# A change to a kernel

A Trainium2 kernel in raw Bass. Each change is traced through the code before it is run; then its result is given, and at the end why.

## The inputs

From the reference program:

~~~python
kernel_name = 'mk_hybrid_d1_jaxref_r8_817ec0'
~~~

The reference program's inputs, by name, type and shape:

~~~text
L0_attn_a_data: float32 [2, 512, 512]
L0_attn_a_mask: int32 [512, 512]
L0_attn_a_weight: float32 [512, 512]
L0_attn_a_bias: float32 [512]
L0_attn_b_in_proj_w: float32 [18560, 512]
L0_attn_b_conv_w: float32 [10240, 1, 4]
L0_attn_b_conv_b: float32 [10240]
L0_attn_b_dt_bias: float32 [128]
L0_attn_b_A_log: float32 [128]
L0_attn_b_D: float32 [128]
L0_attn_b_norm_w: float32 [8192]
L0_attn_b_out_proj_w: float32 [512, 8192]
L0_ffn_gate_w: int32 [512, 1792]
L0_ffn_gate_z: int32 [4, 1792]
L0_ffn_gate_s: float32 [4, 1792]
L0_ffn_up_w: int32 [512, 1792]
L0_ffn_up_z: int32 [4, 1792]
L0_ffn_up_s: float32 [4, 1792]
L0_ffn_down_w: int32 [1792, 512]
L0_ffn_down_z: int32 [14, 512]
L0_ffn_down_s: float32 [14, 512]
~~~

## The kernel

This version passes the check below. Parts that the changes do not touch are left out, as marked.

~~~python
from contextlib import ExitStack
import concourse.bass as bass
from concourse import mybir
P = 128
F32 = mybir.dt.float32
F32R = mybir.dt.float32r
BF16 = mybir.dt.bfloat16
I32 = mybir.dt.int32
ALU = mybir.AluOpType
ACT = mybir.ActivationFunctionType
AX_X = mybir.AxisListType.X
B, S, D = 2, 512, 512
T = B * S // P
KT = D // P
LN_EPS = 1e-5
BLK = 32
I = 1792
IT = I // P
PAIRS = IT // 2
GU = 2 * KT * P
H, HD, NS, CS = 128, 64, 128, 128
G = 8
INNER = H * HD
# ... lines 24 to 26 left out
CPB = S // CS
HG = H // G
PAD = TAPS - 1
QG = HG // 2
PAIR = 2 * HD
JP = INNER // PAIR
K = B * JP
OFFC = CPB - 1
HALF = 4
TPS = CPB // HALF
PASSES = ((0, 0), (0, 1), (1, 0))
def build(nc, x_in, mask_t, wa_t, bias_a, w_in, conv_w, conv_b, dt_bias, a_log, d_res, norm_w, w_out,
          gu_w, gu_z, gu_s, dn_w, dn_z, dn_s, x_mid, e_t, a_parts, out):
    with ExitStack() as ctx:
        def sem(name):
            return ctx.enter_context(nc.semaphore(name))
        def scope():
            inner = ExitStack()
            def sb(name, shape, dt=F32):
                return inner.enter_context(nc.sbuf_tensor(name, shape, dt))
            return inner, sb
        def banks(name):
            inner = ExitStack()
            return inner, [inner.enter_context(nc.psum_tensor(f"{name}{i}", [P, 512], F32)) for i in range(8)]
        banks_ctx, bank = banks("bank")
        ident = ctx.enter_context(nc.sbuf_tensor("ident", [P, P], F32))
        tri = ctx.enter_context(nc.sbuf_tensor("tri", [P, P], F32))
        ones = ctx.enter_context(nc.sbuf_tensor("ones", [P, P], F32))
# ... lines 55 to 72 stand in the diff
                    feed(t)
                nc.vector.bn_stats(n.stats[:, t], n.x[:, t]).then_inc(n.stats_done, 1)
            dve.wait_ge(n.stats_done, 6 * i + 2)
            for t in (2 * i, 2 * i + 1):
                nc.vector.bn_aggr(n.mv[:, t], n.stats[:, t]).then_inc(n.stats_done, 1)
            dve.wait_ge(n.stats_done, 6 * i + 4)
            nc.vector.tensor_scalar(n.rstd[:, 2 * i:2 * i + 2], n.mv[:, 2 * i:2 * i + 2, 1], LN_EPS, None, ALU.add)\
                .then_inc(n.stats_done, 1)
        def norm_root(act, n, i):
            act.wait_ge(n.stats_done, 6 * i + 5)
            nc.scalar.activation(n.rstd[:, 2 * i:2 * i + 2], n.rstd[:, 2 * i:2 * i + 2], ACT.Sqrt)\
                .then_inc(n.std_done, 1)
# ... lines 85 to 90 stand in the diff
                wait.wait_ge(n.turned, t - 1)
            api.tensor_scalar(n.xn[:, t % 2], n.x[:, t], n.mv[:, t, 0:1], n.rstd[:, t:t + 1],
                              ALU.subtract, ALU.mult).then_inc(n.xn_done, 1)
        def norm_turn(pe, n, t):
            pe.wait_ge(n.xn_done, t + 1)
# ... lines 96 to 131 stand in the diff
                self.dn_f = sb(name + "_dn_f", [P, D])
                self.dn = sb(name + "_dn", [P, 2, 2, D], F32R)
# ... lines 134 to 138 left out
            def load_gu(self, sp, p, j):
                def row(a):
                    return a[bass.ds(2 * p + j, 1)]
                sp.dma_start(self.gu_q[j][:], row(gu_w).rearrange("o p c -> p (o c)")).then_inc(self.gu_loaded[j], 16)
                sp.dma_start(self.gu_zr[j][:], row(gu_z).to_broadcast([P, GU])).then_inc(self.gu_loaded[j], 16)
                sp.dma_start(self.gu_sr[j][:], row(gu_s).to_broadcast([P, GU])).then_inc(self.gu_loaded[j], 16)
            def load_dn(self, sp, p, j):
                def row(a):
                    return a[bass.ds(2 * p + j, 1)]
                sp.dma_start(self.dn_q[:, j], row(dn_w).rearrange("o p c -> p (o c)")).then_inc(self.dn_loaded[j], 16)
                sp.dma_start(self.dn_zr[:, j], row(dn_z).to_broadcast([P, D])).then_inc(self.dn_loaded[j], 16)
                sp.dma_start(self.dn_sr[:, j], row(dn_s).to_broadcast([P, D])).then_inc(self.dn_loaded[j], 16)
        def ffn(name, tiles, dst, lead, also_load=None, also_after=None):
            xr, n, lnt = tiles.xr, tiles.n, tiles.lnt
            gu_q, gu_zr, gu_sr, gu_f, gu = tiles.gu_q, tiles.gu_zr, tiles.gu_sr, tiles.gu_f, tiles.gu
# ... lines 154 to 159 left out
            dn_hi, dn_lo = sem(name + "_dn_hi"), sem(name + "_dn_lo")
# ... lines 161 to 167 stand in the diff
                    body(p, False)
                body(PAIRS - 1, True)
            with nc.Block() as block:
                @block.sync
                def _(sp):
# ... lines 173 to 187 left out
                    def deq_gu(p, j):
                        dve.wait_ge(gu_loaded[j], 48 * p + 48)
                        nc.vector.tensor_tensor(gu_q[j][:].bitcast(F32), gu_q[j][:], gu_zr[j][:], ALU.subtract)\
                            .then_inc(gu_sub, 1)
                        dve.wait_ge(gu_sub, 2 * p + (j + 1))
                        if not (isinstance(p, int) and p == 0 and j == 0):
                            dve.wait_ge(gu_lo, 2 * p + j)
                        nc.vector.tensor_tensor(gu_f[:], gu_q[j][:].bitcast(F32), gu_sr[j][:], ALU.mult)\
                            .then_inc(gu_deq, 1)
# ... lines 197 to 258 left out
                    def high_gu(p, j):
                        act.wait_ge(gu_deq, 2 * p + (j + 1))
                        if not (isinstance(p, int) and p == 0):
                            act.wait_ge(u_mm, 4 * p + (2 * j - 2))
                        nc.scalar.activation(gu[:, j, 0], gu_f[:], ACT.Copy).then_inc(gu_hi, 1)
# ... lines 264 to 294 left out
                def _(pe):
                    def body(p, last, first=False):
# ... lines 297 to 315 left out
                        for t in range(T):
# ... lines 317 to 320 left out
                            for i, (j, (a, b)) in enumerate((j, ab) for j in range(2) for ab in PASSES):
                                mm = nc.tensor.matmul(dn_bank[t % 4][:], h[:, j, a, t * P:(t + 1) * P], dn[:, j, b],
# ... lines 323 to 327 left out
                        body(p, False)
# ... lines 329 to 335 stand in the diff
        bias_sb = sb("bias_sb", [P, D])
        rowsum = sb("rowsum", [P, KT * (D // BLK)])
        block_on = sb("block_on", [P, KT * (D // BLK)])
        scope_a.close()
        early, sb = scope()
        wdt_raw = sb("wdt_raw", [P, KT * P])
        cw = sb("cw", [P, CONV // P, TAPS])
        cb = sb("cb", [P, CONV // P])
        nw = sb("nw", [P, JP])
        d_col = sb("d_col", [P, JP])
        dtb_col = sb("dtb_col", [P, 1])
        m_stats = sb("m_stats", [P, T, 6])
        w_raw = sb("w_raw", [P, NR, KT * P])
        w_sb = sb("w_sb", [P, WR, 2, KT * P], F32R)
        m_w, m_stats_done = sem("m_weights_loaded"), sem("m_stats_done")
        w_loaded = [sem(f"w_loaded{j}") for j in range(NR)]
        def load_early(sp):
# ... lines 353 to 355 left out
            sp.dma_start(d_col[:], d_res).then_inc(m_w, 16)
            sp.dma_start(dtb_col[:], dt_bias.rearrange("o h -> h o")).then_inc(m_w, 16)
            sp.dma_start(wdt_raw[:], w_in[DT_T]).then_inc(m_w, 16)
            sp.dma_start(w_raw[:, 0], w_in[B_T]).then_inc(w_loaded[0], 16)
# ... lines 360 to 366 stand in the diff
        class Mixing:
# ... lines 368 to 371 left out
            mm, biased, res = sem("a_mm"), sem("a_biased"), sem("a_res")
            NB = D // BLK
            def sync(self, sp, tiles):
                x_tiles = x_in.rearrange("(t p) d -> p t d", p=P)
                sp.dma_start(mask_sb[:], mask_t).then_inc(self.mask_loaded, 16)
                sp.dma_start(xr[:, 0:4], x_tiles[:, 0:4]).then_inc(self.loaded[0], 16)
                sp.dma_start(wa_raw[:], wa_t).then_inc(self.w_loaded, 16)
                sp.dma_start(xr[:, 4:8], x_tiles[:, 4:8]).then_inc(self.loaded[1], 16)
                sp.dma_start(bias_sb[:], bias_a.to_broadcast([P, D])).then_inc(self.biased_in, 16)
                for j in range(2):
                    tiles.load_gu(sp, 0, j)
                    tiles.load_dn(sp, 0, j)
# ... lines 384 to 451 left out
                def feed(t):
                    dve.wait_ge(self.mm, t + 1)
                    dve.wait_ge(self.biased, t + 1)
                    nc.vector.tensor_tensor(xr[:, t], xr[:, t], bank[t % 4][:], ALU.add).then_inc(self.res, 1)
                    dve.wait_ge(self.res, t + 1)
# ... lines 457 to 526 left out
            def tensor_between(self, pe, n):
                norm_turn(pe, n, 6)
                norm_turn(pe, n, 7)
                pe.wait_ge(self.res, T)
# ... lines 531 to 533 left out
        acc = xr
        scope_s, sb = scope()
        lnt = sb("m_lnt", [P, 2, KT, T * P], F32R)
# ... lines 537 to 540 left out
        psum = ExitStack()
        RING = [psum.enter_context(nc.psum_tensor(f"ring{i}", [P, 512], F32)) for i in range(3)]
        ARG = psum.enter_context(nc.psum_tensor("arg", [P, 2, S], F32))
        XT = psum.enter_context(nc.psum_tensor("xt", [P, S], F32))
        ST = psum.enter_context(nc.psum_tensor("st", [P, S], F32))
        YT = psum.enter_context(nc.psum_tensor("yt", [P, S], F32))
# ... lines 547 to 561 left out
        m_rstd = sbp("m_rstd", [P, T])
# ... lines 563 to 576 left out
        scope_p.close()
        wo_raw = sb("wo_raw", [P, 2, D])
        wo = sb("wo", [P, WOR, 2, D], F32R)
# ... lines 580 to 595 stand in the diff
        scratch_stored = sem("scratch_stored")
# ... lines 597 to 601 left out
        prj_mm, tap_done, conv_part, conv_done = sem("prj_mm"), sem("tap_done"), sem("conv_part"), sem("conv_done")
        silu_x, silu_z, silu_bc = sem("silu_x"), sem("silu_z"), sem("silu_bc")
        gram_mm, btok_mm, gt_done, btok_done = sem("gram_mm"), sem("btok_mm"), sem("gt_done"), sem("btok_done")
        arg_mm, arg_clamped, exp_done, em_done = sem("arg_mm"), sem("arg_clamped"), sem("exp_done"), sem("em_done")
        xt_mm, xdt_done, xdec_done = sem("xt_mm"), sem("xdt_done"), sem("xdec_done")
        st_mm, st_part, st_done, ce_done = sem("st_mm"), sem("st_part"), sem("st_done"), sem("ce_done")
        yt_mm, y_done, y2_done, ysq_done = sem("yt_mm"), sem("y_done"), sem("y2_done"), sem("ysq_done")
        yg_done, yg_hi, yg_lo = sem("yg_done"), sem("yg_hi"), sem("yg_lo")
        out_mm, acc_done = sem("out_mm"), sem("acc_done")
        NG = K // QG
        def need(eng, s, n):
            if n > 0:
                eng.wait_ge(s, n)
# ... lines 615 to 630 left out
        UNIT = {}
        CONVED = {}
        RINGED = {}
# ... lines 634 to 640 left out
        def gram_in(k):
            if k < 0:
                return [0]
            n, q = k // QG + 1, k % QG
            return [n] if q == 5 and n < NG else []
        STEPS = K + 1 + HALF
        for k in range(-1, STEPS):
# ... lines 648 to 653 left out
            grams = [("gram", 0), ("btok", 0)] if k < 0 else []
# ... lines 655 to 660 stand in the diff
            return XT if n else ring_bank(("gram", n))
        def btok_bank(n):
            return ST if n else ring_bank(("btok", n))
# ... lines 664 to 668 left out
        def unit_batch(unit):
            kind, i = unit
# ... lines 671 to 679 stand in the diff
                        if u < NR:
# ... lines 681 to 711 left out
                for k in range(K + 1):
                    load_units(k + 1)
                    if k + 1 < K:
# ... lines 715 to 725 stand in the diff
                        return
                    kind, i = RING_AT[at]
# ... lines 728 to 825 left out
                def project_out(i, t):
                    dst = ring_bank(("out", (i, t)))
                    ring_free(("out", (i, t)))
                    pe.wait_ge(yg_lo, HALF * (i + 1))
                    pe.wait_ge(wo_lo, HALF * (i + 1))
                    for m, (j, (yp, wp)) in enumerate((j, ab) for j in range(HALF * i, HALF * (i + 1))
                                                      for ab in PASSES):
# ... lines 833 to 838 stand in the diff
                        pe.wait_ge(m_lo, t - 5)
                    for k in range(KT):
                        mm = nc.tensor.transpose(LN_BANK[t][:, k * P:(k + 1) * P], m_xn[:, t % 4, k * P:(k + 1) * P],
                                                 ident[:])
                    mm.then_inc(m_turned, 1)
                def project_dt(b):
                    pe.wait_ge(m_lo, 4 * b + 4)
                    pe.wait_ge(wdt_lo, 1)
                    for i, (k, (wp, xp)) in enumerate((k, ab) for k in range(KT) for ab in PASSES):
                        mm = nc.tensor.matmul(ARG[:, b], wdt[:, wp, k * P:(k + 1) * P], lnt[:, xp, k, b * S:(b + 1) * S],
# ... lines 849 to 855 stand in the diff
                            mm = nc.tensor.transpose((XT, ST)[b][:, c * H:(c + 1) * H], dt_h[:, at:at + CS], ident[:])
                        mm.then_inc(dtt_mm, 1)
                def cumulate():
                    for b in range(B):
                        pe.wait_ge(adt_done, b + 1)
                        for c in range(CPB):
                            mm = nc.tensor.matmul(ARG[:, b, c * CS:(c + 1) * CS], a_dt[:, b, c * H:(c + 1) * H], tri[:],
# ... lines 863 to 897 left out
                for k in range(STEPS):
                    if 0 < k < K - 1:
                        project(("x", k + 1))
                    if 1 <= k <= K:
                        outputs(k - 1)
# ... lines 903 to 922 stand in the diff
                    need(act, prj_mm, u - WR + 1)
# ... lines 924 to 947 left out
                def copy_btok(n):
                    act.wait_ge(btok_mm, n + 1)
                    need(act, st_mm, QG * (n - 1))
                    nc.scalar.activation(b_tok[:, n % 2], btok_bank(n)[:, 0:OFFC * NS], ACT.Copy)\
                        .then_inc(btok_done, 1)
# ... lines 953 to 961 left out
                def y_high(k):
                    act.wait_ge(yg_done, k + 1)
                    if k >= OR:
                        act.wait_ge(out_mm, CPB * ((k - OR) // HALF + 1))
                    nc.scalar.activation(ygs[:, k % OR, 0], sz[:, k % 3], ACT.Copy).then_inc(yg_hi, 1)
                def wo_high(j):
                    act.wait_ge(wo_loaded[j % 2], 16 * (j // 2 + 1))
# ... lines 969 to 985 stand in the diff
                nc.scalar.activation(a_neg[:], a_neg[:], ACT.Exp).then_inc(softplus, 1)
# ... lines 987 to 993 stand in the diff
                tap(("c", 0))
                w_high(("x", 1))
                tap(("x", 0))
                for b in range(B):
                    act.wait_ge(cum_mm, b + 1)
                    nc.scalar.activation(cum[:, b * CPB:(b + 1) * CPB].rearrange("p c l -> p (c l)"), ARG[:, b], ACT.Copy)                        .then_inc(cum_done, 1)
# ... lines 1000 to 1011 stand in the diff
# ... lines 1012 to 1014 left out
                copy_btok(0)
                for b in range(B):
# ... lines 1017 to 1023 stand in the diff
                    for j in wo_of(k):
                        wo_high(j)
                    if 0 < k < K - 1:
                        tap(("x", k + 1))
                    for unit in ahead[1:2]:
# ... lines 1029 to 1036 stand in the diff
                    if k + 1 < K:
# ... lines 1038 to 1041 left out
                    for unit in bc_units(k):
# ... lines 1043 to 1050 stand in the diff
                    dst = xc[:, i % 3] if kind == "x" else bc[:, i % 2, "bc".index(kind)]
                    src = ring_bank(unit)
# ... lines 1053 to 1061 left out
                def mask_gram(n):
                    dve.wait_ge(gram_mm, n + 1)
                    nc.vector.tensor_tensor(
                        gt[:, n % 2].rearrange("p (c l) -> p c l", l=CS),
                        gram_bank(n)[:].rearrange("p (c l) -> p c l", l=CS),
                        tri[:].rearrange("p (o l) -> p o l", o=1).to_broadcast([P, CPB, CS]),
                        ALU.mult).then_inc(gt_done, 1)
# ... lines 1069 to 1131 left out
                def accumulate(i, t):
                    at = batch(HALF * i) * CPB + t
                    dve.wait_ge(out_mm, CPB * i + t + 1)
                    if i > 0:
                        dve.wait_ge(acc_done, CPB * (i - 1) + t + 1)
                    if HALF * i % JP == 0:
                        nc.vector.tensor_copy(acc[:, at], ring_bank(("out", (i, t)))[:]).then_inc(acc_done, 1)
# ... lines 1139 to 1145 stand in the diff
                                            lnt[:, 0, :, t * P:(t + 1) * P].bitcast(F32), ALU.subtract).then_inc(m_lo, 1)
                dve.wait_ge(m_stats_done, T)
                for t in range(T):
# ... lines 1149 to 1155 stand in the diff
                    if t >= 4:
                        dve.wait_ge(m_turned, t - 3)
# ... lines 1158 to 1166 stand in the diff
                        .then_inc(pre_done, 1)
                dve.wait_ge(pre_done, B)
# ... lines 1169 to 1177 stand in the diff
                        out=a_dt[:, b].rearrange("p (c h) -> p c h", h=H),
                        in0=(XT, ST)[b][:].rearrange("p (c h) -> p c h", h=H), scalar=-1.0,
                        in1=a_neg[:].rearrange("p (o h) -> p o h", o=1).to_broadcast([P, CPB, H]),
                        op0=ALU.mult, op1=ALU.mult).then_inc(adt_done, 1)
                for b in range(B):
                    nc.vector.tensor_copy(dt_q[:, b * JP:(b + 1) * JP],
                                          (XT, ST)[b][:].rearrange("p (c j h) -> p j c h", c=CPB, h=2)).then_inc(adt_done, 1)
# ... lines 1185 to 1207 stand in the diff
                        conv(("x", k + 1))
                    if k < K:
                        scale_x(k)
                    if 1 <= k <= K:
# ... lines 1212 to 1224 stand in the diff
                    nc.gpsimd.tensor_tensor(w_sb[:, u % WR, 1], w_raw[:, u % NR], w_sb[:, u % WR, 0].bitcast(F32),
                                            ALU.subtract).then_inc(w_lo, 1)
# ... lines 1227 to 1230 left out
                def sum_squares(k):
                    part = ysq[:, batch(k) * S:(batch(k) + 1) * S]
# ... lines 1233 to 1245 left out
                nc.gpsimd.tensor_tensor(wdt[:, 1], wdt_raw[:], wdt[:, 0].bitcast(F32), ALU.subtract).then_inc(wdt_lo, 1)
                w_low(("b", 0))
                w_low(("c", 0))
                w_low(("x", 0))
# ... lines 1250 to 1256 stand in the diff
                pool.wait_ge(cum_exp, 2)
                nc.gpsimd.tensor_tensor(dec_h[:], diff[:].rearrange("p c l -> p (c l)"), dt_h[:], ALU.mult)\
                    .then_inc(dec_done, 1)
                w_low(("z", 1))
                for k in range(STEPS):
# ... lines 1262 to 1268 left out
                    if 1 <= k <= K:
# ... lines 1270 to 1337 stand in the diff
def kernel(**inputs):
# ... lines 1339 to 1343 left out
    def tiles(a, n):
# ... lines 1345 to 1375 left out
    x_mid = nc.dram_tensor("x_mid", (B * S, D), F32, kind="Internal").ap()
# ... lines 1377 to 1382 left out
~~~

## The check

Each version is built for the chip and then run in the instruction-level simulator with its race detector on. The run must end, and the outputs must be finite and agree with the reference within bounds. A version can fail by a data race, a semaphore race, a deadlock, NaN or inf, wrong values, a read of memory that it has not written, or a refusal by the build. The simulator fills memory that was never written with NaN and refuses most reads of bytes that still belong to an earlier tile.

## Change 1, to the kernel above

~~~diff
--- before.py
+++ after.py
@@ -55,18 +55,19 @@
         consts_zero = sem("consts_zero")
         consts_ready = sem("consts_ready")
         class Norm:
-            def __init__(self, name, sb, x):
-                self.x, self.lnt = x, None
+            def __init__(self, name, sb, x, banks):
+                self.x, self.lnt, self.xn, self.banks = x, None, None, banks
                 self.stats = sb(name + "_stats", [P, T, 6])
                 self.mv = sb(name + "_mv", [P, T, 2])
                 self.rstd = sb(name + "_rstd", [P, T])
-                self.xn = sb(name + "_xn", [P, 2, D])
+                self.shift = sb(name + "_shift", [P, T])
                 self.stats_done = sem(name + "_stats_done")
                 self.std_done = sem(name + "_std_done")
                 self.xn_done = sem(name + "_xn_done")
                 self.turned = sem(name + "_turned")
                 self.hi_done = sem(name + "_hi_done")
                 self.lo_done = sem(name + "_lo_done")
+                self.shift_done = sem(name + "_shift_done") if banks is None else None
         def norm_stats(dve, n, i, feed=None):
             for t in (2 * i, 2 * i + 1):
                 if feed:
@@ -85,6 +86,17 @@
         def norm_inverse(dve, n, i):
             dve.wait_ge(n.std_done, i + 1)
             nc.vector.reciprocal(n.rstd[:, 2 * i:2 * i + 2], n.rstd[:, 2 * i:2 * i + 2]).then_inc(n.stats_done, 1)
+        def norm_shift(dve, n, i):
+            dve.wait_ge(n.stats_done, 6 * i + 6)
+            nc.vector.scalar_tensor_tensor(out=n.shift[:, 2 * i:2 * i + 2], in0=n.mv[:, 2 * i:2 * i + 2, 0], scalar=-1.0,
+                                           in1=n.rstd[:, 2 * i:2 * i + 2], op0=ALU.mult, op1=ALU.mult)\
+                .then_inc(n.shift_done, 1)
+        def norm_center_act(act, n, t):
+            act.wait_ge(n.shift_done, t // 2 + 1)
+            if t >= 2:
+                act.wait_ge(n.turned, t - 1)
+            nc.scalar.activation(n.xn[:, t % 2], n.x[:, t], ACT.Identity, bias=n.shift[:, t:t + 1],
+                                 scale=n.rstd[:, t:t + 1]).then_inc(n.xn_done, 1)
         def norm_center(wait, api, n, t):
             wait.wait_ge(n.stats_done, 6 * (t // 2) + 6)
             if t >= 2:
@@ -96,36 +108,44 @@
             if t >= 4:
                 pe.wait_ge(n.lo_done, t - 3)
             for k in range(KT):
-                last = nc.tensor.transpose(bank[4 + t % 4][:, k * P:(k + 1) * P],
+                last = nc.tensor.transpose(n.banks[t % 4][:, k * P:(k + 1) * P],
                                            n.xn[:, t % 2, k * P:(k + 1) * P], ident[:])
             last.then_inc(n.turned, 1)
         def norm_high(act, n, t):
             act.wait_ge(n.turned, t + 1)
             nc.scalar.activation(n.lnt[:, 0, :, t * P:(t + 1) * P],
-                                 bank[4 + t % 4][:].rearrange("p (k c) -> p k c", k=KT),
+                                 n.banks[t % 4][:].rearrange("p (k c) -> p k c", k=KT),
                                  ACT.Copy).then_inc(n.hi_done, 1)
         def norm_low(dve, n, t):
             dve.wait_ge(n.hi_done, t + 1)
             nc.vector.tensor_tensor(n.lnt[:, 1, :, t * P:(t + 1) * P],
-                                    bank[4 + t % 4][:].rearrange("p (k c) -> p k c", k=KT),
+                                    n.banks[t % 4][:].rearrange("p (k c) -> p k c", k=KT),
                                     n.lnt[:, 0, :, t * P:(t + 1) * P].bitcast(F32),
                                     ALU.subtract).then_inc(n.lo_done, 1)
         x_sb_ctx = ExitStack()
         xr = x_sb_ctx.enter_context(nc.sbuf_tensor("xr", [P, T, D], F32))
         ysq = x_sb_ctx.enter_context(nc.sbuf_tensor("ysq", [P, B * S], F32))
         eps_row = x_sb_ctx.enter_context(nc.sbuf_tensor("eps_row", [P, T], F32))
+        x_row = x_sb_ctx.enter_context(nc.sbuf_tensor("x_row", [P, D], F32))
+        def sb_x(name, shape, dt=F32):
+            return x_sb_ctx.enter_context(nc.sbuf_tensor(name, shape, dt))
+        n2 = Norm("n2", sb_x, xr, None)
         class FfnTiles:
-            def __init__(self, name, xr, with_residual):
+            def __init__(self, name, xr, banks, norm=None):
                 self.scope, sb = scope()
-                self.xr = xr
-                self.n = Norm(name + "_n", sb, xr)
-                self.gu_q = [sb(f"{name}_gu_q{j}", [P, GU], I32) for j in range(2)]
-                self.gu_zr = [sb(f"{name}_gu_zr{j}", [P, GU], I32) for j in range(2)]
-                self.gu_sr = [sb(f"{name}_gu_sr{j}", [P, GU]) for j in range(2)]
-                self.x_end = sb(name + "_x_end", [P, T, D]) if with_residual else None
+                self.xr, self.banks = xr, banks
+                self.n = norm or Norm(name + "_n", sb, xr, banks[4:8])
+                self.gu_q = [sb(name + "_gu_q0", [P, GU], I32)]
+                self.gu_zr = [sb(name + "_gu_zr0", [P, GU], I32)]
+                self.gu_sr = [sb(name + "_gu_sr0", [P, GU])]
+                self.gu_f = sb(name + "_gu_f", [P, GU])
+                self.x_end = sb(name + "_x_end", [P, CPB, D]) if norm else None
+                self.n.xn = sb(name + "_xn", [P, 2, D])
                 self.n.lnt = self.lnt = sb(name + "_lnt", [P, 2, KT, T * P], F32R)
-                self.gu_f = sb(name + "_gu_f", [P, GU])
                 self.gu = sb(name + "_gu", [P, 2, 2, GU], F32R)
+                self.gu_q.append(sb(name + "_gu_q1", [P, GU], I32))
+                self.gu_zr.append(sb(name + "_gu_zr1", [P, GU], I32))
+                self.gu_sr.append(sb(name + "_gu_sr1", [P, GU]))
                 self.dn_q = sb(name + "_dn_q", [P, 2, D], I32)
                 self.dn_zr = sb(name + "_dn_zr", [P, 2, D], I32)
                 self.dn_sr = sb(name + "_dn_sr", [P, 2, D])
@@ -161,7 +181,7 @@
             g_mm, u_mm, silu_done = sem(name + "_g_mm"), sem(name + "_u_mm"), sem(name + "_silu_done")
             hf_done, h_hi, h_lo = sem(name + "_hf_done"), sem(name + "_h_hi"), sem(name + "_h_lo")
             dn_mm, res_done, stored = sem(name + "_dn_mm"), sem(name + "_res_done"), sem(name + "_stored")
-            g_bank, u_bank, dn_bank = bank[0:2], bank[2:4], bank[4:8]
+            g_bank, u_bank, dn_bank = tiles.banks[0:2], tiles.banks[2:4], tiles.banks[4:8]
             TOK = T * P // 2
             def loops(eng, body):
                 with eng.Fori(0, PAIRS - 1) as p:
@@ -329,7 +349,8 @@
                     body(PAIRS - 1, True)
         NR, WR, WOR, OR = 2, 4, 2 * HALF - 1, 2 * HALF
         scope_a, sb = scope()
-        na = Norm("na", sb, xr)
+        na = Norm("na", sb, xr, bank[4:8])
+        na.xn = sb("na_xn", [P, 2, D])
         blocks = sb("blocks", [P, P])
         mask_sb = sb("mask_sb", [P, KT, D], I32)
         wa_raw = sb("wa_raw", [P, KT, D])
@@ -360,7 +381,7 @@
             sp.dma_start(w_raw[:, 1], w_in[C_T]).then_inc(w_loaded[1], 16)
         def mixer_stats(t):
             nc.vector.bn_stats(m_stats[:, t], xr[:, t]).then_inc(m_stats_done, 1)
-        f1 = FfnTiles("f1", xr, False)
+        f1 = FfnTiles("f1", xr, bank)
         na.lnt = f1.lnt
         scope_w, sb = scope()
         wa = sb("wa", [P, 2, KT, D], F32R)
@@ -580,16 +601,13 @@
         ygs = sb("ygs", [P, OR, 2, S], F32R)
         scope_s.close()
         early.close()
-        f2 = FfnTiles("f2", acc, True)
-        e_x = sem("e_x_loaded")
         LN_BANK = [XT, ST, YT] + RING + [XT, ST]
-        m_root = sem("m_root")
         m_xn_done, m_turned, m_hi, m_lo = sem("m_xn_done"), sem("m_turned"), sem("m_hi"), sem("m_lo")
         a_in, wdt_hi, wdt_lo = sem("a_log_loaded"), sem("wdt_hi"), sem("wdt_lo")
         dt_mm, pre_done = sem("dt_mm"), sem("pre_done")
-        softplus, dt_done, dtt_mm = sem("softplus"), sem("dt_done"), sem("dtt_mm")
+        softplus, dtt_mm = sem("softplus"), sem("dtt_mm")
         adt_done, cum_mm, cum_done = sem("adt_done"), sem("cum_mm"), sem("cum_done")
-        diff_done, cum_exp, dec_done = sem("diff_done"), sem("cum_exp"), sem("dec_done")
+        cum_exp, dec_done = sem("cum_exp"), sem("dec_done")
         dect_mm, decq_done = sem("dect_mm"), sem("decq_done")
         diag_done, last_mm, last_done = sem("diag_done"), sem("last_mm"), sem("last_done")
         parts_done, rest_done = sem("parts_done"), sem("rest_done")
@@ -655,6 +673,15 @@
             for banked in made[:first] + grams + made[first:] + [("out", it) for it in out_tiles(k)]:
                 RINGED[banked] = len(RINGED)
         RING_AT = sorted(RINGED, key=RINGED.get)
+        psum.close()
+        banks_ctx, bank_e = banks("bank_e")
+        last = RINGED["out", (K // HALF - 1, CPB - 1)] % 3
+        n2.banks = bank_e[4:8]
+        f2 = FfnTiles("f2", acc, [bank_e[i] for i in ((last + 1) % 3, last, (last + 2) % 3, 3, 4, 5, 6, 7)], n2)
+        e_x, x_row_in = sem("e_x_loaded"), sem("x_row_in")
+        ssq_mm, mean_done, root_done = sem("ssq_mm"), sem("mean_done"), sem("root_done")
+        factor_done, end_done = sem("factor_done"), sem("end_done")
+        SUM_AT, END_AT, END_STEP = JP + 6, JP + 12, 6
         def ring_bank(banked):
             return RING[RINGED[banked] % 3]
         def gram_bank(n):
@@ -671,9 +698,8 @@
             return i // G if kind in "bc" else batch(i)
         def wo_of(k):
             return [k - 2] if 2 <= k <= K + 1 else []
-        with nc.Block() as block:
-            @block.sync
-            def _(sp):
+        class Mixer:
+            def sync(self, sp, tiles):
                 def load_units(k):
                     for unit in units_of(k):
                         u = UNIT[unit]
@@ -715,11 +741,18 @@
                         load_args(k + 1)
                     if k >= 1:
                         load_out(k - 1)
+                    for t in range(CPB):
+                        if k == END_AT - 4 + END_STEP * t:
+                            need(sp, end_done, t)
+                            sp.dma_start(x_row[:], x_mid[t * P:(t + 1) * P, :]).then_inc(x_row_in, 16)
                 sp.wait_ge(prj_mm, NU)
-                f2.load_gu(sp, 0, 0)
-                sp.dma_start(f2.x_end[:], x_mid.rearrange("(t p) d -> p t d", p=P)).then_inc(e_x, 16)
-            @block.tensor
-            def _(pe):
+                tiles.load_gu(sp, 0, 0)
+                sp.dma_start(tiles.x_end[:], x_mid.rearrange("(t p) d -> p t d", p=P)[:, CPB:T]).then_inc(e_x, 16)
+                sp.wait_ge(yg_lo, K)
+                tiles.load_gu(sp, 0, 1)
+                for j in range(2):
+                    tiles.load_dn(sp, 0, j)
+            def tensor(self, pe, n):
                 def ring_free(banked):
                     at = RINGED[banked] - 3
                     if at < 0:
@@ -833,6 +866,18 @@
                         mm = nc.tensor.matmul(dst[:], ygs[:, j % OR, yp, t * P:(t + 1) * P], wo[:, j % WOR, wp],
                                               start=(m == 0), stop=(m == 3 * HALF - 1))
                     mm.then_inc(out_mm, 1)
+                def square_sums(b):
+                    pe.wait_ge(ysq_done, JP * (b + 1))
+                    if b == 0:
+                        pe.wait_ge(st_done, SUM_AT)
+                        dst = ST[:, OFFC * PAIR:OFFC * PAIR + CPB]
+                    else:
+                        pe.wait_ge(em_done, K)
+                        dst = ARG[:, 0, 0:CPB]
+                    for t in range(CPB):
+                        at = b * S + t * P
+                        mm = nc.tensor.matmul(dst[:, t:t + 1], ysq[:, at:at + P], ones[:, 0:1], start=True, stop=True)
+                    mm.then_inc(ssq_mm, 1)
                 def turn_norm(t):
                     pe.wait_ge(m_xn_done, t + 1)
                     if t >= 6:
@@ -849,7 +894,7 @@
                                               start=(i == 0), stop=(i == 3 * KT - 1))
                     mm.then_inc(dt_mm, 1)
                 def turn_dt():
-                    pe.wait_ge(dt_done, 1)
+                    pe.wait_ge(pre_done, B + 2)
                     for b in range(B):
                         for c in range(CPB):
                             at = b * S + c * CS
@@ -903,20 +948,40 @@
                     if k < K:
                         arguments(k)
                         turn_x(k)
-                    for n in gram_in(k):
-                        turn_b(n)
+                    for g in gram_in(k):
+                        turn_b(g)
                     if k + 1 < K:
                         project(("z", k + 1))
                     for unit in bc_units(k):
                         project(unit)
                     for i, t in out_tiles(k):
                         project_out(i, t)
-                    for n in gram_in(k):
-                        gram(n)
+                    for g in gram_in(k):
+                        gram(g)
+                    if k == SUM_AT:
+                        square_sums(0)
                     if k < K:
                         states(k)
-            @block.scalar
-            def _(act):
+                    if k == K + 1:
+                        pe.wait_ge(em_done, K)
+                        norm_turn(pe, n, 0)
+                        pe.wait_ge(xdt_done, K)
+                        norm_turn(pe, n, 1)
+                        square_sums(1)
+                    if k == K + 2:
+                        pe.wait_ge(st_done, K)
+                        norm_turn(pe, n, 2)
+                        pe.wait_ge(y_done, K)
+                        norm_turn(pe, n, 3)
+                norm_turn(pe, n, 4)
+                norm_turn(pe, n, 5)
+                pe.wait_ge(mean_done, B)
+                pe.wait_ge(acc_done, CPB * (K // HALF) - 1)
+            def tensor_between(self, pe, n):
+                norm_turn(pe, n, 6)
+                norm_turn(pe, n, 7)
+                pe.wait_ge(acc_done, CPB * (K // HALF))
+            def scalar(self, act, n, high_gu):
                 def w_high(unit):
                     u = UNIT[unit]
                     act.wait_ge(w_loaded[u % NR], 16 * (u // NR + 1))
@@ -969,17 +1034,17 @@
                     if j >= WOR:
                         act.wait_ge(out_mm, CPB * ((j - WOR) // HALF + 1))
                     nc.scalar.activation(wo[:, j % WOR, 0], wo_raw[:, j % 2], ACT.Copy).then_inc(wo_hi, 1)
-                def norm_high(t):
+                def mixer_norm_high(t):
                     act.wait_ge(m_turned, t + 1)
                     nc.scalar.activation(lnt[:, 0, :, t * P:(t + 1) * P],
                                          LN_BANK[t][:].rearrange("p (k c) -> p k c", k=KT), ACT.Copy).then_inc(m_hi, 1)
                 act.wait_ge(m_w, 96)
                 nc.scalar.activation(wdt[:, 0], wdt_raw[:], ACT.Copy).then_inc(wdt_hi, 1)
                 act.wait_ge(m_stats_done, 2 * T + 1)
-                nc.scalar.activation(m_rstd[:], m_rstd[:], ACT.Sqrt).then_inc(m_root, 1)
+                nc.scalar.activation(m_rstd[:], m_rstd[:], ACT.Sqrt).then_inc(softplus, 1)
                 w_high(("b", 0))
                 for t in range(T):
-                    norm_high(t)
+                    mixer_norm_high(t)
                     if t == 1:
                         w_high(("c", 0))
                 act.wait_ge(a_in, 16)
@@ -987,7 +1052,7 @@
                 w_high(("x", 0))
                 act.wait_ge(pre_done, B + 1)
                 nc.scalar.activation(low[:], low[:], ACT.Exp).then_inc(softplus, 1)
-                act.wait_ge(softplus, 2)
+                act.wait_ge(softplus, 3)
                 nc.scalar.activation(low[:], low[:], ACT.Ln, bias=1.0).then_inc(softplus, 1)
                 tap(("b", 0))
                 w_high(("z", 0))
@@ -1000,12 +1065,12 @@
                 act.wait_ge(cum_done, B)
                 nc.scalar.activation(parts[:, 0], cum[:].rearrange("p c l -> p (c l)"), ACT.Copy).then_inc(parts_done, 1)
                 nc.scalar.activation(e_end[:], cum[:, :, CS - 1], ACT.Exp).then_inc(cum_exp, 1)
-                act.wait_ge(diff_done, 1)
+                act.wait_ge(rest_done, 1)
                 nc.scalar.activation(diff[:], diff[:], ACT.Exp).then_inc(cum_exp, 1)
-                act.wait_ge(rest_done, 1)
+                act.wait_ge(rest_done, 2)
                 nc.scalar.activation(parts[:, 1], rest[:], ACT.Copy).then_inc(parts_done, 1)
                 nc.scalar.activation(e_cum[:], cum[:].rearrange("p c l -> p (c l)"), ACT.Exp).then_inc(cum_exp, 1)
-                act.wait_ge(rest_done, 2)
+                act.wait_ge(rest_done, 3)
                 nc.scalar.activation(parts[:, 2], rest[:], ACT.Copy).then_inc(parts_done, 1)
                 tap(("x", 1))
                 w_high(("z", 1))
@@ -1017,7 +1082,16 @@
                     act.wait_ge(last_mm, b + 1)
                     nc.scalar.activation(e_last[:, b * CPB:(b + 1) * CPB].rearrange("p c h -> p (c h)"), (ST, YT)[b][:],
                                          ACT.Copy).then_inc(last_done, 1)
+                def factor_root(b):
+                    act.wait_ge(mean_done, b + 1)
+                    part = eps_row[:, b * CPB:(b + 1) * CPB]
+                    nc.scalar.activation(part, part, ACT.Sqrt).then_inc(root_done, 1)
                 for k in range(STEPS):
+                    if k == SUM_AT + 2:
+                        factor_root(0)
+                    for i in range(2):
+                        if k == END_AT + (2 * i + 1) * END_STEP + 2:
+                            norm_root(act, n, i)
                     ahead = units_of(k + 1)
                     for unit in ahead[0:1]:
                         w_high(unit)
@@ -1029,8 +1103,8 @@
                         w_high(unit)
                     if k < K:
                         exponent(k)
-                    for n in gram_in(k):
-                        copy_btok(n)
+                    for g in gram_in(k):
+                        copy_btok(g)
                     if 1 <= k <= K:
                         y_high(k - 1)
                         square(k - 1)
@@ -1043,8 +1117,25 @@
                         tap(unit)
                         if unit[0] == "c":
                             activate_bc(unit[1])
-            @block.vector
-            def _(dve):
+                    if k == K:
+                        high_gu(0, 0)
+                        norm_center_act(act, n, 0)
+                        norm_center_act(act, n, 1)
+                        norm_high(act, n, 0)
+                        norm_center_act(act, n, 2)
+                        norm_high(act, n, 1)
+                        norm_center_act(act, n, 3)
+                        factor_root(1)
+                        norm_high(act, n, 2)
+                        norm_high(act, n, 3)
+                for i in range(2, 4):
+                    norm_root(act, n, i)
+                    norm_center_act(act, n, 2 * i)
+                    norm_center_act(act, n, 2 * i + 1)
+                    norm_high(act, n, 2 * i)
+                    norm_high(act, n, 2 * i + 1)
+                high_gu(0, 1)
+            def vector(self, dve, n, deq_gu):
                 def conv(unit):
                     kind, i = unit
                     v, tile = CONVED[unit], w_tile(unit) - X_T
@@ -1139,7 +1230,7 @@
                     else:
                         nc.vector.tensor_tensor(acc[:, at], acc[:, at], ring_bank(("out", (i, t)))[:], ALU.add)\
                             .then_inc(acc_done, 1)
-                def norm_low(t):
+                def mixer_norm_low(t):
                     dve.wait_ge(m_hi, t + 1)
                     nc.vector.tensor_tensor(lnt[:, 1, :, t * P:(t + 1) * P],
                                             LN_BANK[t][:].rearrange("p (k c) -> p k c", k=KT),
@@ -1149,7 +1240,7 @@
                     nc.vector.bn_aggr(m_mv[:, t], m_stats[:, t]).then_inc(m_stats_done, 1)
                 dve.wait_ge(m_stats_done, 2 * T)
                 nc.vector.tensor_scalar(m_rstd[:], m_mv[:, :, 1], LN_EPS, None, ALU.add).then_inc(m_stats_done, 1)
-                dve.wait_ge(m_root, 1)
+                dve.wait_ge(softplus, 1)
                 nc.vector.reciprocal(m_rstd[:], m_rstd[:]).then_inc(m_stats_done, 1)
                 dve.wait_ge(m_stats_done, 2 * T + 2)
                 for t in range(T):
@@ -1158,9 +1249,9 @@
                     nc.vector.tensor_scalar(m_xn[:, t % 4], xr[:, t], m_mv[:, t, 0:1], m_rstd[:, t:t + 1],
                                             ALU.subtract, ALU.mult).then_inc(m_xn_done, 1)
                     if t >= 2:
-                        norm_low(t - 2)
-                norm_low(T - 2)
-                norm_low(T - 1)
+                        mixer_norm_low(t - 2)
+                mixer_norm_low(T - 2)
+                mixer_norm_low(T - 1)
                 for b in range(B):
                     dve.wait_ge(dt_mm, b + 1)
                     nc.vector.tensor_scalar(pre[:, b * S:(b + 1) * S], ARG[:, b], dtb_col[:], None, ALU.add)\
@@ -1169,9 +1260,9 @@
                 nc.vector.scalar_tensor_tensor(out=low[:], in0=pre[:], scalar=-1.0, in1=pre[:], op0=ALU.mult,
                                                op1=ALU.min).then_inc(pre_done, 1)
                 conv(("b", 0))
-                dve.wait_ge(softplus, 3)
+                dve.wait_ge(softplus, 4)
                 nc.vector.scalar_tensor_tensor(out=dt_h[:], in0=pre[:], scalar=0.0, in1=low[:], op0=ALU.max,
-                                               op1=ALU.add).then_inc(dt_done, 1)
+                                               op1=ALU.add).then_inc(pre_done, 1)
                 for b in range(B):
                     dve.wait_ge(dtt_mm, b + 1)
                     nc.vector.scalar_tensor_tensor(
@@ -1185,23 +1276,82 @@
                 conv(("c", 0))
                 dve.wait_ge(cum_done, B)
                 nc.vector.tensor_tensor(diff[:], cum[:, :, CS - 1:CS].to_broadcast([P, T, CS]), cum[:],
-                                        ALU.subtract).then_inc(diff_done, 1)
+                                        ALU.subtract).then_inc(rest_done, 1)
                 conv(("x", 0))
                 dve.wait_ge(parts_done, 1)
                 nc.vector.tensor_tensor(rest[:], cum[:].rearrange("p c l -> p (c l)"), parts[:, 0], ALU.subtract)                    .then_inc(rest_done, 1)
                 dve.wait_ge(parts_done, 2)
-                dve.wait_ge(rest_done, 1)
+                dve.wait_ge(rest_done, 2)
                 nc.vector.tensor_tensor(rest[:], rest[:], parts[:, 1], ALU.subtract).then_inc(rest_done, 1)
                 mask_gram(0)
                 for b in range(B):
                     dve.wait_ge(dect_mm, b + 1)
                     nc.vector.tensor_copy(dec_q[:, b * JP:(b + 1) * JP],
                                           XT[:].rearrange("p (c j h) -> p j c h", c=CPB, h=2)).then_inc(decq_done, 1)
+                def factor_mean(b):
+                    dve.wait_ge(ssq_mm, b + 1)
+                    if b == 0:
+                        dve.wait_ge(st_mm, SUM_AT + 1)
+                    src = ARG[:, 0, 0:CPB] if b else ST[:, OFFC * PAIR:OFFC * PAIR + CPB]
+                    nc.vector.tensor_scalar(eps_row[:, b * CPB:(b + 1) * CPB], src, 1.0 / INNER, LN_EPS,
+                                            ALU.mult, ALU.add).then_inc(mean_done, 1)
+                def factor(b):
+                    dve.wait_ge(root_done, b + 1)
+                    part = eps_row[:, b * CPB:(b + 1) * CPB]
+                    nc.vector.reciprocal(part, part).then_inc(factor_done, 1)
+                def end_tile(t):
+                    b = t // CPB
+                    dve.wait_ge(acc_done, CPB * (JP // HALF * (b + 1) - 1) + t % CPB + 1)
+                    dve.wait_ge(factor_done, b + 1)
+                    if b:
+                        dve.wait_ge(e_x, 16)
+                        x = f2.x_end[:, t - CPB]
+                    else:
+                        dve.wait_ge(x_row_in, 16 * (t + 1))
+                        x = x_row[:]
+                    nc.vector.scalar_tensor_tensor(out=acc[:, t], in0=acc[:, t], scalar=eps_row[:, t:t + 1], in1=x,
+                                                   op0=ALU.mult, op1=ALU.add).then_inc(end_done, 1)
+                    dve.wait_ge(end_done, t + 1)
+                    nc.vector.bn_stats(n.stats[:, t], acc[:, t]).then_inc(n.stats_done, 1)
+                def end_pair(i):
+                    dve.wait_ge(n.stats_done, 6 * i + 2)
+                    for t in (2 * i, 2 * i + 1):
+                        nc.vector.bn_aggr(n.mv[:, t], n.stats[:, t]).then_inc(n.stats_done, 1)
+                    dve.wait_ge(n.stats_done, 6 * i + 4)
+                    nc.vector.tensor_scalar(n.rstd[:, 2 * i:2 * i + 2], n.mv[:, 2 * i:2 * i + 2, 1], LN_EPS, None, ALU.add)\
+                        .then_inc(n.stats_done, 1)
                 for k in range(STEPS + 1):
+                    if k == SUM_AT + 3:
+                        factor(0)
+                    for t in range(CPB):
+                        if k == END_AT + END_STEP * t:
+                            end_tile(t)
+                            if t % 2:
+                                end_pair(t // 2)
+                    for i in range(2):
+                        if k == END_AT + (2 * i + 1) * END_STEP + 4:
+                            norm_inverse(dve, n, i)
+                            norm_shift(dve, n, i)
+                    if k == K + 2:
+                        factor_mean(1)
                     if 2 <= k <= K + 1:
                         y_low(k - 2)
                     for i, t in out_tiles(k - 1):
                         accumulate(i, t)
+                    if k == K + 1:
+                        norm_low(dve, n, 0)
+                        norm_low(dve, n, 1)
+                    if k == K + 2:
+                        factor(1)
+                        norm_low(dve, n, 2)
+                    if k > K + 1:
+                        end_tile(CPB + k - K - 2)
+                    if k == K + 2:
+                        norm_low(dve, n, 3)
+                    if k == K + 3:
+                        end_pair(2)
+                        norm_inverse(dve, n, 2)
+                        norm_shift(dve, n, 2)
                     if k < K:
                         decay_c(k)
                     if k + 1 < K:
@@ -1212,13 +1362,24 @@
                         gate(k - 1)
                     if k < K:
                         mask_em(k)
+                        if k == SUM_AT:
+                            factor_mean(0)
                         carry(k)
-                    for n in gram_in(k):
-                        mask_gram(n)
+                    for g in gram_in(k):
+                        mask_gram(g)
                     for unit in bc_units(k):
                         conv(unit)
-            @block.gpsimd
-            def _(pool):
+                    if k == K:
+                        deq_gu(0, 0)
+                end_pair(3)
+                norm_low(dve, n, 4)
+                norm_low(dve, n, 5)
+                norm_inverse(dve, n, 3)
+                norm_shift(dve, n, 3)
+                norm_low(dve, n, 6)
+                norm_low(dve, n, 7)
+                deq_gu(0, 1)
+            def gpsimd(self, pool, n, low_gu):
                 def w_low(unit):
                     u = UNIT[unit]
                     pool.wait_ge(w_hi, u + 1)
@@ -1250,7 +1411,7 @@
                 w_low(("z", 0))
                 w_low(("x", 1))
                 pool.wait_ge(cum_exp, 1)
-                pool.wait_ge(dt_done, 1)
+                pool.wait_ge(pre_done, B + 2)
                 nc.gpsimd.tensor_tensor(pre[:].rearrange("p (c h) -> p c h", h=H), ident[:].rearrange("p (o h) -> p o h", o=1).to_broadcast([P, T, H]),
                                         e_end[:].rearrange("p (c o) -> p c o", o=1).to_broadcast([P, T, H]),
                                         ALU.mult).then_inc(diag_done, 1)
@@ -1270,68 +1431,9 @@
                         sum_squares(k - 1)
                     for unit in ahead[2:]:
                         w_low(unit)
-        psum.close()
-        banks_ctx, bank = banks("bank_e")
-        class Ending:
-            ssq_mm, mean_done, root_done = sem("ssq_mm"), sem("mean_done"), sem("root_done")
-            factor_done, done = sem("factor_done"), sem("e_done")
-            def sync(self, sp, tiles):
-                tiles.load_gu(sp, 0, 1)
-                for j in range(2):
-                    tiles.load_dn(sp, 0, j)
-            def gpsimd(self, pool, n, low_gu):
-                for t in range(4):
-                    norm_center(pool, nc.gpsimd, n, t)
                 low_gu(0, 0)
-                for t in range(4, T):
-                    norm_center(pool, nc.gpsimd, n, t)
                 low_gu(0, 1)
-            def vector(self, dve, n, deq_gu):
-                dve.wait_ge(self.ssq_mm, 1)
-                nc.vector.tensor_scalar(eps_row[:], bank[0][:, 0:T], 1.0 / INNER, LN_EPS, ALU.mult, ALU.add)\
-                    .then_inc(self.mean_done, 1)
-                deq_gu(0, 0)
-                dve.wait_ge(self.root_done, 1)
-                nc.vector.reciprocal(eps_row[:], eps_row[:]).then_inc(self.factor_done, 1)
-                dve.wait_ge(self.factor_done, 1)
-                dve.wait_ge(e_x, 16)
-                def feed(t):
-                    nc.vector.scalar_tensor_tensor(out=acc[:, t], in0=acc[:, t], scalar=eps_row[:, t:t + 1],
-                                                   in1=f2.x_end[:, t], op0=ALU.mult, op1=ALU.add).then_inc(self.done, 1)
-                    dve.wait_ge(self.done, t + 1)
-                for i in range(T // 2):
-                    norm_stats(dve, n, i, feed)
-                    norm_inverse(dve, n, i)
-                    if i > 0:
-                        norm_low(dve, n, 2 * i - 2)
-                        norm_low(dve, n, 2 * i - 1)
-                norm_low(dve, n, T - 2)
-                norm_low(dve, n, T - 1)
-                deq_gu(0, 1)
-            def scalar(self, act, n, high_gu):
-                act.wait_ge(self.mean_done, 1)
-                nc.scalar.activation(eps_row[:], eps_row[:], ACT.Sqrt).then_inc(self.root_done, 1)
-                high_gu(0, 0)
-                for i in range(T // 2):
-                    norm_root(act, n, i)
-                    if i > 0:
-                        norm_high(act, n, 2 * i - 2)
-                        norm_high(act, n, 2 * i - 1)
-                norm_high(act, n, T - 2)
-                norm_high(act, n, T - 1)
-                high_gu(0, 1)
-            def tensor(self, pe, n):
-                for t in range(T):
-                    mm = nc.tensor.matmul(bank[0][:, t:t + 1], ysq[:, t * P:(t + 1) * P], ones[:, 0:1],
-                                          start=True, stop=True)
-                mm.then_inc(self.ssq_mm, 1)
-                for t in range(4):
-                    norm_turn(pe, n, t)
-                pe.wait_ge(self.mean_done, 1)
-            def tensor_between(self, pe, n):
-                for t in range(4, T):
-                    norm_turn(pe, n, t)
-        ffn("f2", f2, out, Ending())
+        ffn("f2", f2, out, Mixer())
         f2.scope.close()
         x_sb_ctx.close()
         banks_ctx.close()
~~~

### Trace

1. Hunks in order.
- Norm: takes `banks`, adds `shift` and `shift_done`, loses its own `xn`; new `norm_shift` and `norm_center_act`; turn/high/low go through `n.banks`.
- `x_sb_ctx`: adds `x_row` and the n2 statistics.
- FfnTiles: new allocation order, x_end halved to CPB tiles, xn after x_end, gu_q1/zr1/sr1 after gu.
- `ffn`: banks come from tiles. `na` gets its xn by hand. f1 gets `bank`.
- f2 and bank_e are created after the RINGED tables; new semaphores; SUM_AT = 70, END_AT = 76, END_STEP = 6.
- Mixer becomes the lead of ffn f2: sync loads x_row, gu(0,0), x_end, then gu(0,1) and dn.
- PE: square_sums and norm turns inside the steps. dt_done, diff_done, m_root are merged into pre_done, rest_done, softplus.
- ACT: roots, centring, highs. DVE: factors, end_tile, end_pair, lows, deq. Pool: low_gu only. Ending is removed.

2. Merged semaphores. softplus: Sqrt gives 1, then a_neg Exp 2, low Exp 3, Ln 4. The waits are 1, 3 and 4, all increments on ACT. pre_done: two adds, the low min (B+1 = 3), dt_h (B+2 = 4), all DVE; PE and Pool wait for 4. rest_done: diff 1, rest 2, rest 3; ACT waits 1, 2, 3 and DVE waits 2 before the second subtraction. The counts agree.

3. x_row. For t = 0, 1, 2, 3 the DMA is issued at k = 72, 78, 84, 90, behind `need(sp, end_done, t)`. DVE end_tile(t) runs at k = 76, 82, 88, 94 and waits `x_row_in, 16 * (t + 1)`. One DMA is in flight at a time, since end_done t implies DMA t-1 had landed. Closed for both data and semaphore.

4. acc. K = 128, JP = 64. Batch 0's last group is i = 15; the wait is acc_done ≥ 4*15 + t + 1, which is its accumulate. Batch 1 uses acc[:, 4..7], so scaling tiles 0..3 in place collides with nothing. For batch 1, i = 31 gives 4*31 + t%4 + 1. Closed.

5. Square sums. b = 0 writes ST columns 384..387 after `st_done, SUM_AT` (70) and ysq_done ≥ 64. DVE reads after ssq_mm 1 and st_mm 71, which is after PE's following states matmul on that bank; before step 71's states write, st_done 71 can be expected from carry(70), which stands after factor_mean(0) in DVE's order. b = 1 uses ARG[:, 0] after em_done 128. Its ysq wait is 128, both halves written by Pool before it. Nothing open in the printed part.

6. PSUM in the overlay. The old order is ring0..2 = banks 0..2, ARG = 3, 4, XT = 5, ST = 6, YT = 7. n2.banks = 4..7. Turn 0 hits ARG's second bank after em_done K; turn 1 hits XT after xdt_done K; turn 2 ST after st_done K; turn 3 YT after y_done K. Turn 4 waits lo_done 1 inside norm_turn. Each has its gate.

7. Does the tail deadlock? DVE at k = 128 does deq_gu(0,0), whose loads only need prj_mm NU. ACT at 128 does high_gu, centres 0 and 1 (shift_done 1), high 0 (turned 1 by PE at 129), centre 2 (turned 1), high 1, centre 3 (turned 2), then factor_root(1), which needs mean_done 2 from DVE at 130. DVE at 129 does y_low(127), accumulates, then lows 0 and 1, which need hi_done 2: already issued by ACT before factor_root. factor_mean(1) needs ssq_mm 2, posted by PE at 129 after turn 1 (xn_done 2). At 130 factor(1) needs root_done 2, reached; low 2 needs turned 3, PE 130. ACT's norm_root(2) needs stats_done 17, from end_pair(2) at DVE 131; norm_inverse(2) there waits std_done 3. The chain advances.

8. SBUF overlay: which bytes do the early loads hit? f2 is allocated after `scope_s.close()` and `early.close()`, so it starts where `early` started. Bytes per partition of `early`: wdt_raw 4*128*4 = 2048, so 0..2048. cw follows with CONV // P rows of TAPS fp32. With CONV = 8192 + 2*8*128 = 10240 and four taps (both defined in omitted lines) it is 1280 bytes, 2048..3328. cb 320, to 3648. nw 64*4 = 256, to 3904. d_col 256, to 4160. dtb_col 4 and m_stats 192 end near 4356. w_raw follows to about 8452, w_sb to about 24836.

9. Layout of f2 before the change: stats 192, mv 64, rstd 32, xn 4096, together 4384. gu_q0 then began near 4384, just past m_stats. The 4 KiB xn, written only after the mixer block had ended, lay over cw, cb, nw and d_col; the first early DMA landed in w_raw and w_sb, which prj_mm NU retires.

10. Layout after: n2's statistics live in x_sb_ctx, and `self.n.xn = sb(name + "_xn", ...)` comes after x_end. The first tensor of f2 is `self.gu_q = [sb(name + "_gu_q0", [P, GU], I32)]`, GU = 1024, so 0..4096. It covers wdt_raw, cw, cb, nw and most of d_col; gu_zr0 at 4096..8192 takes the rest of d_col. Small alignment padding does not move them out.

11. Are these still live when the load goes out? The printed gate is `sp.wait_ge(prj_mm, NU)` followed by `tiles.load_gu(sp, 0, 0)`. The last projection, ("x", 127) or ("z", 127), is on PE at k = 126. prj_mm says that PE has finished, not that ACT and DVE have. ACT's tap and DVE's `conv(("x", k + 1))` of that unit come after it, and taps and biases are cw and cb. Per-column nw and d_col belong to the gating and the residual, with gate(127) on DVE at k = 128. The reading lines are omitted, but these tensors have JP columns, one per j, and step 127 is the last column, 63.

12. Could SP be late by other waits? load_out's waits are omitted. With two wo_raw slots, load 127 needs wo_low(125), on Pool at k = 127, which follows wo_high(125) on ACT. That covers ACT's tap at 126, not DVE's conv of x 127 nor gate(127). load_args likewise concerns step 127's input buffers. The wait `sp.wait_ge(yg_lo, K)`, which would cover them, stands only after load_gu(0, 0) and x_end. The DMA write is therefore unordered with DVE reads of cw, cb, nw or d_col. The Trainium skill's DMA page orders a DMA only by the semaphore its issuing engine waits for.

13. Other overlays. x_end at 16384..24576 lies in w_sb, retired by prj_mm. gu_f at 12288..16384 lies in w_sb too. xn at 24576..28672 and lnt from 28672 lie mostly over m_lnt, dead after the projections. gu starts at 61440, over buffers whose lines are omitted; undecided. gu_q1 and dn wait for yg_lo K.

14. Weighing. Semaphore counts, PSUM hand-over and the tail order hold. The fault met first is the gu_q0 load over the convolution and gating constants, with step 128's work still to come. The race detector should name it whatever values happen to be read. The remaining doubt is the omitted reading lines and the exact base address. The forecast is a data race in SBUF.

Verdict before the run: it fails with a data race (chance of passing: 27 in 100).

### Result

The version failed with a data race.

~~~text
RaceCondition: Single-core race (core 0)
READ(nw) without proper synchronization with prior op WRITE(f2_gu_q0) that updates f2_gu_loaded0 to 16, but this READ only waited on f2_gu_loaded0 >= 0. The prior op is SDMA packets on HWDGE queue of SP (qSPDynamicHW) engines 0,1,2,3,4,5,6,7,8,9,10,11,12,13,14,15 (#1168 on engine 0).
Prior Instruction I-3469 :  SP DMACopy wait:S[prj_mm]>=288 out=[dt.int32@f2_gu_q0_set:[[1024, 128], [1, 1024]]] in=[dt.int32@gu_w_set:[[1024, 128], [1, 1024]]] queue=qSPDynamicHW mode=Copy oob_is_err=True cce_op=AluOpType.bypass single_packet=False ant_dge_precooked=True  update:S[f2_gu_loaded0]+=16
Current Instruction I-8716 : DVE TensorScalarPtr wait:S[silu_z]>=127 out=[dt.float32@sz_set:[[1536, 128], [1, 512]]] in=[dt.float32@y_set:[[1024, 128], [1, 512]], dt.float32@nw_set+62:[[64, 128], [1, 1]], dt.float32@sz_set:[[1536, 128], [1, 512]]] op0=AluOpType.mult reverse0=False op1=AluOpType.mult reverse1=False apply_transpose=False is_tensor_scalar_addr=False is_scalar_tensor_tensor=True is_tensor_tensor_scan=False negate_second_output=False  update:S[yg_done]++1
~~~

## Trying a fix

Steps 8 to 12 found this fault: `f2_gu_q0` at 0..4096 covers `nw`. I-3469 is issued after prj_mm>=288, while I-8716, the DVE gate reading nw column 62 and raising `yg_done`, can still be pending. SP needs the final `yg_done`; waiting for `yg_lo` K there would deadlock, since `deq_gu(0, 0)` precedes `y_low(127)`.

~~~diff
--- before.py
+++ after.py
@@ -747,4 +747,5 @@
                             sp.dma_start(x_row[:], x_mid[t * P:(t + 1) * P, :]).then_inc(x_row_in, 16)
                 sp.wait_ge(prj_mm, NU)
+                sp.wait_ge(yg_done, K)
                 tiles.load_gu(sp, 0, 0)
                 sp.dma_start(tiles.x_end[:], x_mid.rearrange("(t p) d -> p t d", p=P)[:, CPB:T]).then_inc(e_x, 16)
~~~

`gate(127)` raises `yg_done` to K, after the last DVE convolution and likely after every tap and activation it depends on, so `cw`, `cb`, `nw` and `d_col` should be retired. It stands before `deq_gu(0, 0)` in DVE's order, so no cycle is seen. `yg_done` has one increment per gate. The remaining risk is a second overlay, by `lnt`, `gu`, `gu_q1` or the `dn` tiles, over buffers in left-out lines. Chance of passing: 66 in 100.

The patched version deadlocked.

~~~text
DeadlockException: Deadlock detected!
simulate(): machine quiescent with 36 timeline(s) still parked — deadlock:
  core 0 I-10275: parked on SemWait { wait: SyncWait { sync_type: semaphore, id: 193, ant_name: Some("wo_hi"), wait_mode: sem_ge_imm, wait_value: Some(128), wait_reg: None }, receive_overhead_ns: 35 }
  core 0 I-10277: parked on DeviceAcquire { device: Engine { engine: Pool, component: WAIT_STAGE }, role: OTHER, parts: DeviceParts { mask: 65535, mode: 0 } }
  core 0 I-10279: parked on DeviceAcquire { device: Engine { engine: Pool, component: WAIT_STAGE }, role: OTHER, parts: DeviceParts { mask: 65535, mode: 0 } }
  core 0 I-10281: parked on DeviceAcquire { device: Engine { engine: Pool, component: WAIT_STAGE }, role: OTHER, parts: DeviceParts { mask: 65535, mode: 0 } }
[cut]
~~~

### A second try, on top of the first

The first race is no longer reported, and a deadlock it likely hid shows. I-10275, on Pool by the parked lines behind it, waits for wo_hi 128; the listing is cut. That increment is `wo_high(127)`: `wo_of` gives 127 at k = 129, while the change parks ACT inside k = 128 on `norm_high(act, n, 0)`, needing `turned` 1. PE turns tile 0 at 129, after `project_out(31, 0)`, likely scheduled there since `end_tile(4)` runs at DVE 130. That product waits for `wo_lo` 128, hence Pool, hence `wo_hi` 128: a cycle missed by step 7, independent of `yg_done`. Turning tiles earlier is insufficient, because `norm_high(act, n, 2)` needs PE 130. ACT must issue `wo_high(K - 1)` before the normalisation tail, once. It waits for `out_mm` 4 * ((127 - 7) // 4 + 1) = 124, group 30, which PE likely completes by k = 128.

~~~diff
--- before.py
+++ after.py
@@ -1097,5 +1097,5 @@
                     for unit in ahead[0:1]:
                         w_high(unit)
-                    for j in wo_of(k):
+                    for j in (wo_of(k) if k <= K else []):
                         wo_high(j)
                     if 0 < k < K - 1:
@@ -1120,4 +1120,5 @@
                             activate_bc(unit[1])
                     if k == K:
+                        wo_high(K - 1)
                         high_gu(0, 0)
                         norm_center_act(act, n, 0)
~~~

`wo_hi` still rises once per j in order, now reaching 128 before ACT enters the tail. Pool can raise `wo_lo` 128, PE can pass `project_out(31, 0)` and turn tiles 0 and 1, and the later waits for `mean_done` 2 and `turned` 3 advance. The slot and load waits inside `wo_high` are unchanged. Left-out waits in `load_out`, and SBUF overlays by `lnt`, `gu` or the late `dn` loads, remain the risk. Chance of passing: 68 in 100.

The patched version passed the check.

The run confirms that the race and the deadlock are gone together. The `yg_done` wait was run alone in the first try, which deadlocked; the move of `wo_high(127)` was not run without it, and the patched version was not run on a chip. The patch cures both: SP waits for the gate that reads `nw` last, and ACT issues `wo_high(127)` before it parks. It gives up issuing `x_end` before `yg_done` reaches K, though step 13 puts `x_end` over `w_sb`, retired by `prj_mm`. The tries guessed at left-out lines for `load_out` and the output schedule.

## Why change 1 failed

The rule, from the code and the message: a DMA into reused bytes must be ordered after their last reader, and a matmul count says nothing of DVE's later gates. Before the change, `xn` lay over `nw` and was written only after the mixer block, so the early load met no live constant.

A chip could be harmed too: the code leaves the DMA write and the DVE read unordered, so gate weights can be replaced by quantised integers.

The second fault has its own rule, from the queue orders: an engine must not wait inside a step for work that another engine can reach only after the first engine's next step. `wo_high(127)` was such a next-step call, behind `norm_high(act, n, 0)`.

The trace in hindsight. Steps 8 to 11 decided the race: the overlay arithmetic, then the `prj_mm` gate.

Step 7, "The chain advances", is false, as the first try's run bears out: ACT step 128 stops before it can issue `wo_high(127)`. The failing version likely has that deadlock as well, hidden because the race was met first; this rests on the left-out output schedule.

Step 12's "not DVE's conv of x 127" is likely false: DVE likely issues it before `gate(125)`, and ACT's step 126 `y_high` waits for that gate. If so, `cw` and `cb` in that step's conclusion were already retired, and the hazard was in the gates' constants. This rests on left-out `load_out` waits.

The reported read, of column 62, is `gate(126)` in step 127, one step before the gate that step 11 names. Step 14's claim that "the tail order" holds repeats the error of step 7 and is false as well.

To carry over. When a prefetch into reused SBUF keeps its wait but the tensor order changes, recompute which old tensors lie under it and find each one's last reader. When work moves into a pipelined loop's last steps, follow every engine's queue order, including waits of older calls in the same step.
